# A change to a kernel

A Trainium2 kernel in raw Bass. Each change is traced through the code before it is run; then its result is given, and at the end why.

## The inputs

From the reference program:

~~~python
kernel_name = 'mk_flamingo_gated_d1_seqx_r2_a8a510'
~~~

The reference program's inputs, by name, type and shape:

~~~text
x: float32 [2, 2048, 512]
ctx_1024: float32 [2, 154, 512]
g_xattn: float32 [1]
g_ffn: float32 [1]
L0_ffn_gate_w: float32 [8, 512]
L0_ffn_expert_w: float32 [8, 512, 512]
~~~

## The kernel

This version passes the check below. Parts that the changes do not touch are left out, as marked.

~~~python
from contextlib import ExitStack
import concourse.bass as bass
from concourse import mybir
ALU = mybir.AluOpType
ACT = mybir.ActivationFunctionType
F32 = mybir.dt.float32
BF16 = mybir.dt.bfloat16
F16 = mybir.dt.float16
U32 = mybir.dt.uint32
I32 = mybir.dt.int32
AX = mybir.AxisListType
P = 128
BIG = 1e30
EPS = 1e-5
def flamingo_block(nc, x_d, ctx_d, gx_d, gf_d, gate_d, exp_d, out_d):
    B, T, C = x_d.shape
    S = ctx_d.shape[1]
    E = gate_d.shape[0]
    CH = C // P
    NT = B * T // P
    GT = 4
    NG = NT // GT
    GW = GT * P
    GB = NG // B
    ORDER = [b * GB + g for g in (0, GB - 1, 1, GB - 2) for b in range(B)]
    SM = P
    SR = S - SM
    H = S // 2
    assert S == 2 * H and GB == 4
    UNITS = [(i % B, h, ORDER[i] % GB) for i in range(NG) for h in range(2)]
    NU = len(UNITS)
    NB = 32
    W = T // NB
# ... lines 34 to 36 left out
    NS = H + NB - 1
    PAD = NB
    HP = 80
    SG = S + E
    SEG = HP + PAD
# ... lines 42 to 52 left out
    TB = NT // B
    KT = K * TB
    JT = KT + E - 1
    assert B == 2 and T >= P
# ... lines 57 to 70 left out
    G = E + 1
    x2_d = [nc.dram_tensor(f"x2_rows{b}", (T, C), F32, kind="Internal").ap() for b in range(B)]
    dist_d = nc.dram_tensor("dist_rows", (ROWS, T), F32, kind="Internal").ap()
    stop_d = nc.dram_tensor("stops", (P, NS), F32, kind="Internal").ap()
    with ExitStack() as ctx:
        def sb(name, shape, dt=F32):
            return ctx.enter_context(nc.sbuf_tensor(name, shape, dt))
        def sem(name):
            return ctx.enter_context(nc.semaphore(name))
        psum = ctx.enter_context(nc.psum_tensor("psum", [P, 8, 512], F32))
        x = sb("tokens", [P, NT, C])
        big = sb("big", [P, CH, B * T])
        xT = big
        expT = big[:, :, :].rearrange("p c n -> p (c n)").rearrange("p (e c d) -> p e c d", e=E, c=CH)
        prow = sb("prow", [P, 2 * B * T], BF16)
        pmain = prow[:, 0:B * T].rearrange("p (b t) -> p b t", b=B)
        prest = prow[:, B * T:2 * B * T].rearrange("p (b t) -> p b t", b=B)
        flat = x[:, :, :].rearrange("p t c -> p (t c)")
        half = NT * C // 2
# ... lines 90 to 116 left out
        turnm, turnr = early[:, 0:HP], early[:, HP:2 * HP]
        thirds, third = early[:, 2 * HP:2 * HP + THIRDS], early[:, 2 * HP + THIRDS:2 * HP + 2 * THIRDS]
        counting = early[:, 2 * HP + 2 * THIRDS:2 * HP + 2 * THIRDS + W1]
        lanei = sb("lane_numbers", [P, 2], U32)
        lv = sb("lane_values", [P, 16])
        (cls, size, per, base, leave, inner, edge, outer, blk, sign, offs, offj, starts, inlane, jv, jcol) = (
            lv[:, k:k + 1] for k in range(16))
# ... lines 124 to 134 left out
        gw = prow[64:64 + E, :].bitcast(F32)[:, 0:C]
        cgT = flat[0:G, dlo + DR * CS * W1:dlo + DR * CS * W1 + B * (SM + SR3)].rearrange("p (b r) -> p b r", b=B)
        assert B * (SM + SR3) <= C and dlo + DR * CS * W1 + C <= half and (2 * NS + 1) * TW // 2 + NS <= half
# ... lines 138 to 140 left out
        HT = T // 2
        ticks = sb("ticks", [P, HT], F16)
        bigtile = prow[32:32 + PAD, :].bitcast(F32)[:, 0:T]
        ident = sb("ident", [P, P])
        ones = sb("ones", [1, P])
        am = sb("am", [P, B, C])
        ar = sb("ar", [P, B, C])
        aTf = sb("aT", [P, max(B * CH * SG, C + JT * KT // 2 + K * TB * E)])
        aT = aTf[:, 0:B * CH * SG].rearrange("p (b c n) -> p b c n", b=B, c=CH)
        junk = aTf[:, 0:C]
        cst = sb("ctx_stats", [P, 2, B, 6])
        cmv = sb("ctx_moments", [P, 2, B, 2])
        aa = sb("ctx_norms", [P, 2, B])
        aam, aar = aa[:, 0, :], aa[0:SR, 1, :]
        auxs = sb("aux", [P, NT])
        sm = sb("sm", [P, B, 3, C + G], BF16)
        srs = sb("srs", [SR3, B, C + G], BF16)
        eps = sb("eps", [P, 1])
        gates = sb("gates", [P, 2])
        tgates = sb("tgates", [P, 2])
# ... lines 161 to 173 stand in the diff
        held = work[:, 2:4, :].rearrange("p k c -> p (k c)").bitcast(F16).rearrange("p (k c) -> p k c", k=2)
        stopr = work[:, 0:2, :].rearrange("p k c -> p (k c)")[:, 0:2 * (P + 160)].rearrange("p (k r) -> p k r", k=2)
        dsq, dst = work[:, 0:2, :], work[:, 2:4, :]
        gwT = sb("gwT", [P, CH, G])
        sc = sb("sc", [P, 4, NT])
        ssq, sd2 = bb, auxs
        rs2 = sb("rs2", [P, NT])
        nm2 = sb("nm2", [P, NT])
        af, rf = (a[:, :, :].rearrange("p b c -> p (b c)") for a in (am, ar))
        ug = rf[:, NT * E:NT * E + TB * G].rearrange("p (t e) -> p t e", e=G)
        logit, seen = (
            rf[:, NT * E + TB * G + k * TB * E:NT * E + TB * G + (k + 1) * TB * E]
            .rearrange("p (t e) -> p t e", e=E) for k in range(2))
        order = rf[:, NT * E + TB * G + 2 * TB * E:NT * E + TB * G + 3 * TB * E].rearrange("p (e t) -> p e t", e=E)
        tops = rf[:, NT * E + TB * G + 3 * TB * E:NT * E + TB * G + 3 * TB * E + 3 * TB].rearrange(
# ... lines 189 to 204 left out
        tilen = aTf[:, C:C + JT * KT // 2].bitcast(BF16).rearrange("p (j i) -> p j i", i=KT)
# ... lines 206 to 209 left out
        sl = NT * E + TB * G + 3 * TB * E + 3 * TB
        rests = rf[:, sl:sl + 2 * KT].rearrange("p (k i) -> p k i", k=2)
        pieces = rf[:, sl + 2 * KT:sl + 2 * KT + 3 * KT // 2].bitcast(BF16).rearrange("p (k i) -> p k i", k=3)
# ... lines 213 to 222 left out
        scale = sb("tile_shares", [P, B, JT])
        earlier = sb("earlier", [P, P], BF16)
        onesq = sb("onesq", [P, P], BF16)
        keep = aTf[:, C + JT * KT // 2:C + JT * KT // 2 + N]
        full = sb("full", [P, TB])
        tiles = sb("tiles", [P, JT])
        share = st6[:, 0:K * NT // 6 + 1, :].rearrange("p t k -> p (t k)")[:, 0:K * NT].rearrange("p (k t) -> p k t", k=K)
        xin = x[:, 0:UX, :]
        xinT = x[:, UX:2 * UX, :].rearrange("p h (c n) -> p h c n", c=CH)
        zeros = sb("zeros", [P, E])
        def yout(n):
# ... lines 234 to 236 left out
            rows = prow[:, 0:T] if k < 6 else prow[:, B * T:B * T + T]
            return rows.bitcast(F32)[:, k % 2 * C:(k % 2 + 1) * C]
# ... lines 239 to 249 left out
        lanes = stagef[:, GT * C:2 * GT * C].bitcast(BF16).rearrange("p (n i) -> p n i", i=KT)
        s_x = [sem(f"x_in{g}") for g in range(NG)]
        s_ctx = sem("ctx_in")
        s_ctr = sem("ctx_rest_in")
# ... lines 254 to 256 left out
        s_big = sem("pad_rows_set")
# ... lines 258 to 260 left out
        s_zero = sem("rest_rows_zeroed")
        s_ctxv = sem("ctx_parts")
        s_ident = sem("identity_set")
        s_cc = sem("ctx_centred")
        s_aam = sem("ctx_norms")
        s_aab = sem("ctx_norms_turned")
        s_eps = sem("eps_set")
        s_edge = sem("wave_border_set")
        s_aTp = sem("ctx_transposed")
        s_aT = sem("ctxT_copied")
        s_stat = sem("stats")
        s_std = sem("std")
# ... lines 273 to 275 left out
        s_ev = sem("squares_by_token")
# ... lines 277 to 287 left out
        s_code = sem("codes_laid")
# ... lines 289 to 295 left out
        s_w = [sem(f"expert_in{i}") for i in range(2)]
# ... lines 297 to 301 left out
        s_gt2 = sem("gate_turned")
        s_gwc = sem("gateT_copied")
# ... lines 304 to 351 left out
        s_out = [sem(f"tokens_stored{g}") for g in range(NG)]
# ... lines 353 to 355 left out
        exp_v = exp_d.rearrange("e (k p) c -> e p k c", p=P)
        def seg(b, h):
            return PAD + (2 * b + h) * SEG
        def skewed(b, h, s0, n):
            row = seg(b, h) - (NB - 1) + s0
            at = dist_d[row:row + n, (NB - 1) * W:NB * W]
            return bass.AP(at.tensor, at.offset, [[T - W, NB], [T, n], [1, W]])
        def tile_of(t):
            return x[:, bass.ds(t, 1), :].rearrange("p o c -> p (o c)")
        def column_of(a, t, j):
            return a[:, bass.ds(t, 1), j:j + 1].rearrange("p o c -> p (o c)")
# ... lines 367 to 373 stand in the diff
        RING = (4, 5, 0, 1, 2, 3)
        AR = len(RING)
        SQUARED = [[], [], [16, 17], [18, 19], [20, 21, 22], [23, 24, 25], [26, 27], [28, 29, 30], [31]]
        SCALED = [[], [16, 17], [18, 19], [20, 21, 22], [23, 24, 25], [26, 27, 28], [29, 30, 31]]
        ALIGNED = [[], [18, 19], [20, 21, 22], [23, 24, 25], [26, 27, 28], [29, 30, 31]]
        LATE = (4, 5, 4, 5, 4, 5, 6, 4, 5, 6, 4, 5, 6, 4, 5, 6)
        COUNTS = (7, 6)
        def bank(t):
            return RING[t % AR] if t < TB else LATE[t - TB]
# ... lines 383 to 388 stand in the diff
            for k in range(2 * B + 1):
                sp.dma_start(dist_d[k * SEG:k * SEG + PAD, :], bigtile[:, :]).then_inc(s_pad, 16)
            def distances_out(u):
                b, h, g = UNITS[u]
                at = (GB - 1 - g if h else g) * GW
                sp.wait_ge(s_dd, u + 1)
                sp.dma_start(dist_d[seg(b, h):seg(b, h) + HP, at:at + GW], dst[0:HP, u % 2, :]).then_inc(s_do[u % 2], 16)
            def chunk(k):
                n = min(CS, NS - k * CS)
                units = NU // 2 if k == 0 else NU
                for i in range(2):
                    sp.wait_ge(s_do[i], 16 * (units // 2))
                if k >= DR:
                    sp.wait_ge(s_row, (k - DR + 1) * CS)
                for h in range(2):
                    for b in range(B):
                        q = (2 * h + b) * NB
                        sp.dma_start(dring[q:q + NB, k % DR, 0:n, 1:W1], skewed(b, h, k * CS, n)).then_inc(
                            s_dr[k % DR], 16)
            for u in range(NU // 2):
                distances_out(u)
            sp.wait_ge(s_pad, 16 * (2 * B + 1))
            sp.wait_ge(s_tr, CH * (NG - 1))
            sp.wait_ge(s_stat, GT * (NG - 1))
            chunk(0)
            for u in range(NU // 2, NU):
# ... lines 415 to 417 left out
            sp.wait_ge(s_fill, len(FILLS))
            for g in range(GB):
                sp.dma_start(x[:, GT * g:GT * g + GT, :], x_v[g]).then_inc(s_x[g], 16)
            sp.wait_ge(s_stop, 2)
            sp.dma_start(stop_d[:, :], stops[:, :]).then_inc(s_so, 16)
            sp.wait_ge(s_so, 16)
            for h in range(2):
                for b in range(B):
                    q = (2 * h + b) * NB
                    at = stop_d[q:q + 1, 0 if h else NB - 1:NS]
                    sp.dma_start(stopr[q:q + NB, 0, h * H:(h + 1) * H],
                                 bass.AP(at.tensor, at.offset, [[NS + 1 if h else NS - 1, NB], [1, H]])).then_inc(s_si, 16)
            for g in (GB, GB + 1):
                sp.dma_start(x[:, GT * g:GT * g + GT, :], x_v[g]).then_inc(s_x[g], 16)
            def x2_out(t):
                b = t // TB
                sp.wait_ge(s_xn2, t + 1)
                sp.dma_start(x2_d[b][(t % TB) * P:(t % TB + 1) * P, :], x2[:, t % NX, :]).then_inc(s_x2[t % NX], 16)
            for t in range(TB):
                x2_out(t)
            sp.wait_ge(s_xi[1], 16)
            for g in (2, 3):
                sp.dma_start(out_v[g], x[:, GT * g:GT * g + GT, :]).then_inc(s_out[g], 16)
            sp.wait_ge(s_invs, 1)
            for g in (GB + 2, GB + 3):
                sp.dma_start(x[:, GT * g:GT * g + GT, :], x_v[g]).then_inc(s_x[g], 16)
            for t in range(TB, NT):
                x2_out(t)
            for g in range(GB, NG):
                sp.wait_ge(s_x1, GT * (g + 1))
                sp.dma_start(out_v[g], x[:, GT * g:GT * g + GT, :]).then_inc(s_out[g], 16)
        @block.gpsimd
        def _(pool):
            nc.gpsimd.memset(ar[0:SR3, :, :], 0.0).then_inc(s_zero, 1)
            nc.gpsimd.memset(ident[:, :], 0.0).then_inc(s_pc, 1)
# ... lines 453 to 458 stand in the diff
            nc.gpsimd.memset(zeros[:, :], 0.0).then_inc(s_const, 1)
            nc.gpsimd.memset(onesq[:, :], 1.0).then_inc(s_pc, 1)
            nc.gpsimd.iota(lanei[:, 0:1], [[0, 1]], base=0, channel_multiplier=1).then_inc(s_const, 1)
            nc.gpsimd.iota(counting[:, :], [[1, W + 1]], base=1, channel_multiplier=0,
                           allow_small_or_imprecise_dtypes=True).then_inc(s_const, 1)
            nc.gpsimd.iota(thirds[:, :], [[-3, THIRDS]], base=0, channel_multiplier=1,
# ... lines 465 to 474 left out
            nc.gpsimd.affine_select(out=turnm[:, :], in_=turnm[:, :], compare_op=ALU.not_equal, fill=1.0,
                                    base=1 - S, pattern=[[1, HP]], channel_multiplier=1).then_inc(s_const, 1)
            nc.gpsimd.affine_select(out=turnr[:, :], in_=turnr[:, :], compare_op=ALU.not_equal, fill=1.0,
                                    base=1 - SR, pattern=[[1, HP]], channel_multiplier=1).then_inc(s_const, 1)
# ... lines 479 to 490 left out
                                    pattern=[[1, P]], channel_multiplier=-1).then_inc(s_const, 1)
            nc.gpsimd.iota(ticks[:, :], [[1, HT]], base=0, channel_multiplier=0,
                           allow_small_or_imprecise_dtypes=True).then_inc(s_late, 1)
            nc.gpsimd.iota(numbers[:, :, :], [[0, K], [P, TB]], base=0, channel_multiplier=1,
                           allow_small_or_imprecise_dtypes=True).then_inc(s_late, 1)
            nc.gpsimd.iota(down[:, :], [[-1, E]], base=E, channel_multiplier=0,
# ... lines 497 to 503 stand in the diff
                n += 1
                pool.wait_ge(s_ctxv, n)
                for p0, p1 in (((0, SR3),), ((32, 64), (64, SR3)), ((64, SR3),))[k]:
                    nc.gpsimd.tensor_copy(srs[p0:p1, :, 0:C], ar[p0:p1, :, :]).then_inc(s_ctxv, 1)
                    n += 1
                    pool.wait_ge(s_ctxv, n)
                if k < 2:
                    p0 = (0, 64)[k]
                    nc.gpsimd.tensor_tensor(am[:, :, :], am[:, :, :], sm[:, :, k, 0:C], ALU.subtract).then_inc(s_ctxv, 1)
                    pool.wait_ge(s_ctxv, n + 1)
                    nc.gpsimd.tensor_tensor(ar[p0:SR3, :, :], ar[p0:SR3, :, :], srs[p0:SR3, :, 0:C],
                                            ALU.subtract).then_inc(s_ctxv, 1)
# ... lines 516 to 520 left out
            pool.wait_ge(s_tr, CH * NG)
            pool.wait_ge(s_stat, NT)
# ... lines 523 to 530 left out
            nc.gpsimd.memset(cgT[:, :, SM:SM + SR3], 0.0).then_inc(s_cgw, 1)
# ... lines 532 to 540 left out
            for k in range(3):
                nc.gpsimd.tensor_copy(sm[:, :, k, C:C + G], cgx[:, :, :]).then_inc(s_cgp, 1)
                n += 1
                pool.wait_ge(s_cgp, n)
                for p0, p1 in (((0, SR3),), ((32, 64), (64, SR3)), ((64, SR3),))[k]:
                    nc.gpsimd.tensor_copy(srs[p0:p1, :, C:C + G], cgr[p0:p1, :, :]).then_inc(s_cgp, 1)
                    n += 1
                    pool.wait_ge(s_cgp, n)
                if k < 2:
                    p0 = (0, 64)[k]
                    nc.gpsimd.tensor_tensor(cgx[:, :, :], cgx[:, :, :], sm[:, :, k, C:C + G],
                                            ALU.subtract).then_inc(s_cgp, 1)
                    pool.wait_ge(s_cgp, n + 1)
                    nc.gpsimd.tensor_tensor(cgr[p0:SR3, :, :], cgr[p0:SR3, :, :], srs[p0:SR3, :, C:C + G],
                                            ALU.subtract).then_inc(s_cgp, 1)
                    n += 2
                    pool.wait_ge(s_cgp, n)
            for i in range(2):
                pool.wait_ge(s_do[i], 16 * (NU // 2))
# ... lines 560 to 602 left out
                pool.wait_ge(s_add[b], 16 * JT)
        @block.vector
        def _(v):
            chain = [0]
            def link(ins):
                chain[0] += 1
                ins.then_inc(s_vc, 1)
# ... lines 610 to 616 stand in the diff
                for k in range(3):
                    v.memset(mring[:, k, 0:1], BIG)
                link(v.memset(rring[:, RR - 1, :], BIG))
                link(v.tensor_scalar(rring[:, RR - 1, 0:1], edge, -1.0, BIG, ALU.mult, ALU.add))
                link(v.memset(inner, 1.0))
                v.memset(outer, 0.0)
                v.memset(sign[0:P // 2, :], 1.0)
                v.memset(sign[P // 2:P, :], -1.0)
                v.memset(offj[0:P // 2, :], 0.0)
                link(v.memset(offj[P // 2:P, :], float(T - 1)))
                v.memset(side[:, :], 0.0)
                for q in range(2 * B):
                    v.memset(inner[q * NB:q * NB + 1, :], 0.0)
                    link(v.memset(outer[q * NB:q * NB + 1, :], BIG))
                for q in range(2 * B):
                    b = q % B
                    v.memset(side[q * NB:(q + 1) * NB, b:b + 1], 1.0)
            def ctx_centred(r):
                a = am if r == 0 else ar[0:SR3, :, :]
# ... lines 636 to 638 left out
                else:
                    v.wait_ge(s_ctr, 48)
                for b in range(B):
                    ins = v.bn_stats(cst[0:n, r, b, :], a[:, b, :])
                link(ins)
                for b in range(B):
                    ins = v.bn_aggr(cmv[0:n, r, b, :], cst[0:n, r, b, :])
                link(ins)
                for b in range(B):
                    ins = v.tensor_scalar(ctxc[0:n, 2 * r + b, :], a[:, b, :], cmv[0:n, r, b, 0:1], None, ALU.subtract)
                ins.then_inc(s_cc, 1)
# ... lines 650 to 675 stand in the diff
                    t = GT * g + k
                    got = psum[:, 4 + k // 2, k % 2 * SG:(k % 2 + 1) * SG]
# ... lines 678 to 700 stand in the diff
            link(v.tensor_reduce(cls, third[:, :], AX.X, ALU.add))
            link(v.scalar_tensor_tensor(cls, cls, -3.0, thirds[:, 0:1], ALU.mult, ALU.add))
            link(v.tensor_scalar(cls, cls, 3.0, None, ALU.add))
            link(v.tensor_scalar(leave, cls, 2.0, None, ALU.is_equal))
            link(v.tensor_tensor(size, cls, leave, ALU.add))
            link(v.tensor_scalar(size, size, 1.0, 0.5, ALU.add, ALU.mult))
            link(v.scalar_tensor_tensor(leave, leave, -6.0, cls, ALU.mult, ALU.add))
            link(v.tensor_scalar(leave, leave, 1.0, CODE / 2, ALU.add, ALU.mult))
            link(v.tensor_scalar(base, size, CODE, None, ALU.mult))
            link(v.reciprocal(per, size))
            link(v.tensor_scalar(lanei[:, 1:2], lanei[:, 0:1], NB - 1, None, ALU.bitwise_and))
            link(v.tensor_copy(blk, lanei[:, 1:2]))
            link(v.tensor_scalar(blk, blk, -float(W), float(W * (NB - 1)), ALU.mult, ALU.add))
            link(v.tensor_scalar(offs, blk, -2.0, None, ALU.add))
            link(v.scalar_tensor_tensor(offs, offs, sign, offj, ALU.mult, ALU.add))
            v.memset(codes[:, 0:1], 0.0)
            link(v.tensor_scalar(codes[:, 1:W1 + 1], counting[:, :], CODE, size, ALU.add, ALU.mult))
            link(v.tensor_scalar(col2[:, :], counting[:, 0:W], blk, 2.0, ALU.add, ALU.mult))
            for k, f in enumerate((1.0, -0.5, -4.0 * W)):
                ins = v.tensor_scalar(eye[:, k, :], ident[:, :], f, None, ALU.mult)
# ... lines 721 to 728 stand in the diff
            link(v.tensor_scalar(dedge, dedge, edge, None, ALU.add))
            for s in range(NS):
                up = rring[:, (s - 1) % RR, :]
                own = rring[:, s % RR, :]
                if s >= 1:
                    v.wait_ge(s_row, s)
# ... lines 735 to 741 left out
                if s - RR >= H - 1:
                    v.wait_ge(s_mk, s - RR - (H - 1) + 1)
# ... lines 744 to 754 left out
            def fill(i):
                s0, s1 = FILLS[i]
                v.wait_ge(s_tabc, -(-s1 // CS))
                cells = slice(s0 * TW, s1 * TW)
# ... lines 759 to 764 left out
            hl = slice(0, P // 2)
# ... lines 766 to 793 left out
            v.tensor_scalar(bests[:, n2:2 * n2].rearrange("p (b q) -> p b q", b=B), spread(joint[:, 0:1], [[1, B], [0, NB]]),
                            -1.0, float(T), ALU.mult, ALU.add).then_inc(s_join, 1)
# ... lines 796 to 799 left out
            link(v.tensor_tensor(jv, starts, blk, ALU.subtract))
            link(v.tensor_scalar(inlane, jv, 0.0, None, ALU.is_ge))
            link(v.scalar_tensor_tensor(inlane, jv, float(W), inlane, ALU.is_lt, ALU.mult))
# ... lines 803 to 807 left out
            v.tensor_scalar(itab[:, H:NS, TW - 1], last[:, 0:NB - 1], jv, base, ALU.mult, ALU.add)
# ... lines 809 to 821 left out
            link(v.tensor_scalar(y, owns, per, CODE, ALU.mult, ALU.subtract))
            v.tensor_scalar(ok, y, 0.0, None, ALU.is_gt)
            link(v.tensor_scalar(z, y, sign, offs, ALU.mult, ALU.add))
            link(v.scalar_tensor_tensor(ok, y, float(W1), ok, ALU.is_le, ALU.mult))
            v.tensor_tensor(stops[0:P // 2, :], z[0:P // 2, :], ok[0:P // 2, :], ALU.mult).then_inc(s_stop, 1)
            v.tensor_tensor(stops[P // 2:P, :][:, ::-1], z[P // 2:P, :], ok[P // 2:P, :], ALU.mult).then_inc(s_stop, 1)
            hi = slice(P // 2, P)
            v.wait_ge(s_si, 16 * 2 * B)
            v.tensor_copy(stopr[hl, 1, 0:H - 1], stopr[hl, 0, 1:H])
            v.tensor_copy(stopr[hl, 1, H - 1:H], jcol[hl, :])
            v.tensor_copy(stopr[hi, 1, H + 1:S], stopr[hi, 0, H:S - 1])
            link(v.tensor_copy(stopr[hi, 1, H:H + 1], jcol[hi, :]))
            for k in range(2):
                ins = v.tensor_copy(stopr[:, k, 160:160 + SR3].rearrange("p (j r) -> p j r", j=3)[:, :, 0:SR],
                                    spread(stopr[:, k, SM:SM + 1], [[0, 3], [1, SR]]))
# ... lines 837 to 843 left out
            link(v.tensor_scalar(limits[:, 1, :, :, :], limits[:, 0, :, :, :], float(HT), None, ALU.subtract))
            def cells(b, half, between=lambda: None):
                n = 2 * (2 * b + half)
                cols = slice(half * HT, (half + 1) * HT)
# ... lines 848 to 871 left out
            def scales(b):
                ts = slice(b * TB, (b + 1) * TB)
                v.wait_ge(s_sd2, b + 1)
                lnk(v.reciprocal(rs2[:, ts], sd2[:, ts]))
                v.tensor_tensor(sc[:, 0, ts], sc[:, 0, ts], rs2[:, ts], ALU.mult).then_inc(s_dif, 1)
            def choose(b, between=lambda: None):
                ts = slice(b * TB, (b + 1) * TB)
                v.wait_ge(s_u, TB * (b + 1))
                v.wait_ge(s_xgs, 2 * NG)
# ... lines 881 to 884 left out
                v.scalar_tensor_tensor(nm2[:, ts], ug[:, :, E], -1.0, mv[:, ts, 0], ALU.mult,
                                       ALU.subtract).then_inc(s_m2, 1)
                marks = hot[:, :].rearrange("p (e k t) -> p k e t", e=E, k=K)
                across = [[1, TB], [0, E]]
                for k in range(K):
# ... lines 890 to 896 left out
                    if k == 0:
                        lnk(mark)
                        lnk(v.scalar_tensor_tensor(logit[:, :, :], marks[:, 0, :, :].rearrange("p e t -> p t e"), -BIG, logit[:, :, :],
# ... lines 900 to 903 left out
                lnk(v.tensor_tensor(sc[:, 0, ts], tops[:, 1, :], tops[:, 0, :], ALU.subtract))
            def place_choices(b):
# ... lines 906 to 908 left out
                v.tensor_tensor(place, upto, total, ALU.subtract).then_inc(s_gt, 1)
# ... lines 910 to 915 left out
                lnk(v.tensor_tensor(tbeg[:, :], tend[:, :], ntl, ALU.subtract))
                lnk(v.tensor_tensor(place, place, before, ALU.add))
                lnk(v.scalar_tensor_tensor(place.rearrange("p (e n) -> p e n", e=E),
                                           spread(tbeg[:, 0:1], [[1, E], [0, KT]]), float(P),
# ... lines 920 to 931 left out
            def own_tiles(b):
# ... lines 933 to 935 left out
                lnk(v.tensor_scalar(owner, owner, float(E - 1), None, ALU.min))
# ... lines 937 to 952 left out
            def pads(b):
                v.wait_ge(s_rank, b + 1)
                place_e = padpos[:, 0:E]
                lnk(v.scalar_tensor_tensor(place_e, ntl, -float(P), spread(upto[:, KT - 1:KT], [[KT, E]]),
                                           ALU.mult, ALU.add))
                lnk(v.scalar_tensor_tensor(place_e, place_e, float(P), psum[:, 7, 2 * P:2 * P + E], ALU.add, ALU.add))
                v.tensor_copy(padpos[:, E:LAST], lane[:, :])
                lnk(v.scalar_tensor_tensor(place_e, inl[:, :], float(2 * P), place_e, ALU.mult, ALU.add))
# ... lines 961 to 966 left out
            def lay_shares(b):
                ts = slice(b * TB, (b + 1) * TB)
# ... lines 969 to 971 left out
                lnk(v.reciprocal(sc[:, 3, ts], sc[:, 2, ts]))
# ... lines 973 to 979 left out
                lnk(v.tensor_tensor(left[0], part, split[0], ALU.subtract))
                lnk(v.tensor_copy(split[1], left[0]))
                lnk(v.tensor_tensor(left[1], left[0], split[1], ALU.subtract))
# ... lines 983 to 988 left out
            def ids(b):
                v.wait_ge(s_inv, b + 1)
                v.tensor_copy(gids[:, b, :], psum[:, 7, 0:JT])
                v.tensor_scalar(aids[:, b, :], psum[:, 7, 0:JT], float(b * T), None, ALU.add).then_inc(s_ids, 1)
            def shares_by_tile(b):
                v.wait_ge(s_invs, b + 1)
                v.tensor_reduce(scale[:, b, :], psum[:, 7, P:P + PARTS * JT].rearrange("p (s j) -> p j s", s=PARTS),
# ... lines 996 to 1026 left out
                add_context(t)
            ids(1)
            for t in (29, 30, 31):
                add_context(t)
            scales(1)
            lay_shares(1)
            shares_by_tile(1)
# ... lines 1034 to 1043 stand in the diff
                g = ORDER[i]
                act.wait_ge(s_stat, GT * (i + 1))
                if i == 0:
# ... lines 1047 to 1052 stand in the diff
                lo, cnt = (0, SM) if r == 0 else (SM, SR)
                got = psum[:, AT[n], 0:CH * cnt].rearrange("p (c i) -> p c i", c=CH)
                if r == 0:
                    nc.scalar.mul(aT[:, b, :, 0:H], got[:, :, 0:H], -2.0)
                nc.scalar.mul(aT[:, b, :, S + H - lo - cnt:S + H - max(lo, H)][:, :, ::-1],
                              got[:, :, max(lo, H) - lo:cnt], -2.0).then_inc(s_aT, 1)
            def context_norms_turned():
                act.wait_ge(s_aab, 1)
                nc.scalar.copy(aab[0:HP, :], psum[0:HP, 7, P:P + B]).then_inc(s_aab, 1)
            def gate_centred():
                act.wait_ge(s_gin, 16)
                nc.scalar.activation(dst[64:64 + E, 1, :], gw[:, :], ACT.Copy, scale=-1.0 / C,
# ... lines 1065 to 1067 left out
            def gate_turned():
                act.wait_ge(s_gt2, 1)
                got = psum[:, 6, P:P + CH * E].rearrange("p (c e) -> p c e", c=CH)
                for b in range(B):
                    nc.scalar.copy(aT[:, b, :, S:SG], got).then_inc(s_gwc, 1)
                nc.scalar.copy(gwT[:, :, 0:E], got).then_inc(s_gwc, 1)
            def copy(i, c):
                g = ORDER[i]
                act.wait_ge(s_tr, CH * i + c + 1)
                nc.scalar.copy(xT[:, c, g * GW:(g + 1) * GW], psum[:, TR[c], :]).then_inc(s_tra, 1)
            def distances(u):
                b, h, g = UNITS[u]
                act.wait_ge(s_d2, u + 1)
                if h:
# ... lines 1082 to 1088 stand in the diff
                    act.wait_ge(s_do[u % 2], 16 * (u // 2))
# ... lines 1090 to 1115 stand in the diff
                    act.wait_ge(s_lane, 1)
                n0, n1 = k * (NS + 1) // 4, (k + 1) * (NS + 1) // 4
                nc.scalar.copy(words[:, n0:n1, 0:W1 + 1], bass.AP(codes[:, :].tensor, codes[:, :].offset,
                                                                  [codes[:, :].ap[0], [0, n1 - n0], [1, W1 + 1]])).then_inc(
# ... lines 1120 to 1129 stand in the diff
                act.wait_ge(s_cgw, 1)
                got = psum[0:G, 3, 0:B * S]
                nc.scalar.mul(cgT[:, :, 0:SM], got.rearrange("p (b r) -> p b r", b=B)[:, :, 0:SM],
                              tgates[0:G, 0:1]).then_inc(s_cgc, 1)
                for b in range(B):
                    rest = psum[0:G, 3, b * S + SM:b * S + SM + 1]
                    nc.scalar.mul(cgT[:, b, SM:SM + SR3].rearrange("p (k r) -> p k r", k=3)[:, :, 0:SR],
                                  bass.AP(rest.tensor, rest.offset, [rest.ap[0], [0, 3], [1, SR]]),
# ... lines 1138 to 1145 left out
            def expert_in(n):
                act.wait_ge(s_wt, n + 1)
                nc.scalar.copy(expT[:, n // CH, n % CH, :], psum[:, n % 2, :]).then_inc(s_wc, 1)
            def table(c):
                s0, s1 = c * CS, min((c + 1) * CS, NS)
                act.wait_ge(s_tabp, c + 1)
                nc.scalar.activation(itab[:, s0:s1, 2:W + 2],
                                     psum[:, 5 + c % 2, 0:(s1 - s0) * W].rearrange("p (s w) -> p s w", w=W),
                                     ACT.Relu, scale=size).then_inc(s_tabc, 1)
            def keep_last(s):
                m = s - (H - 1)
# ... lines 1157 to 1163 left out
            for c in range(NC):
                for s in range(max(H - 1, c * CS), min(NS, (c + 1) * CS)):
# ... lines 1166 to 1171 left out
                if c < E:
                    for n in range(CH):
                        expert_in(CH * c + n)
                    if c + 2 < E:
                        act.wait_ge(s_wt, CH * (c + 1))
                        act.dma_start(stage[:, c % 2, :, :], exp_v[c + 2]).then_inc(s_w[c % 2], 16)
            def lane_numbers():
                nc.scalar.copy(lanes[:, :, :], bass.AP(stripe[:, :].tensor, stripe[:, :].offset,
# ... lines 1180 to 1182 left out
            def squares(t):
# ... lines 1184 to 1188 left out
                nc.scalar.activation(junk, x[:, t, :], ACT.Square, bias=nm2[:, t:t + 1],
                                     accum_out=ssq[:, t:t + 1]).then_inc(s_sq, 1)
            def root(b):
                ts = slice(b * TB, (b + 1) * TB)
                act.wait_ge(s_sq, (b + 1) * TB)
                nc.scalar.activation(sd2[:, ts], ssq[:, ts], ACT.Sqrt, scale=1.0 / C,
# ... lines 1195 to 1201 left out
            def members_turned(b):
                act.wait_ge(s_oneh, b + 1)
                nc.scalar.copy(members_by_slot(b), sets_of(b)[:, SETS - 1, :, :].rearrange("p j i -> p i j")).then_inc(s_mem, 1)
            def shares(b):
                act.wait_ge(s_dif, b + 1)
                ts = slice(b * TB, (b + 1) * TB)
# ... lines 1208 to 1221 left out
            def copy_in(n):
# ... lines 1223 to 1225 left out
                nc.scalar.copy(xinT[:, n % UX, :, :].rearrange("p c n -> p (c n)"), psum[:, n % UP, :]).then_inc(s_yc, 1)
            def copy_out(n):
# ... lines 1228 to 1234 left out
                nc.scalar.mul(yout(n), psum[:, UP + n % UP, :], scale[:, b, j:j + 1]).then_inc(s_ye, 1)
# ... lines 1236 to 1249 left out
                    act.wait_ge(s_invs, 1)
                    lane_numbers()
                if n == len(SQUARED) - 1:
                    shares(1)
        @block.tensor
        def _(pe):
# ... lines 1256 to 1261 stand in the diff
                                              ident[0:cnt, 0:cnt])
                ins.then_inc(s_aTp, 1)
# ... lines 1264 to 1274 stand in the diff
                ins.then_inc(s_gt2, 1)
            def transposes(i):
                g = ORDER[i]
                pe.wait_ge(s_x[g], 16)
                for c in range(CH):
                    if i:
                        pe.wait_ge(s_tra, CH * (i - 1) + c + 1)
                    for k in range(GT):
                        ins = nc.tensor.transpose(psum[:, TR[c], k * P:(k + 1) * P],
                                                  x[:, GT * g + k, c * P:(c + 1) * P], ident[:, :])
                    ins.then_inc(s_tr, 1)
            def products(i):
                b, at = ORDER[i] // GB, ORDER[i] * GW
                pe.wait_ge(s_tra, CH * (i + 1))
                for k in range(GT):
                    if i and k % 2 == 0:
                        pe.wait_ge(s_ev, GT * (i - 1) + k + 2)
                        pe.wait_ge(s_xgs, 2 * (i - 1) + k // 2 + 1)
                    to = psum[:, 4 + k // 2, k % 2 * SG:(k % 2 + 1) * SG]
                    for c in range(CH):
                        ins = nc.tensor.matmul(to, xT[:, c, at + k * P:at + (k + 1) * P], aT[:, b, c, :],
                                               start=(c == 0), stop=(c == CH - 1))
                    ins.then_inc(s_d1, 1)
# ... lines 1298 to 1323 stand in the diff
            turned_back(NG - 1)
            def expert_turn(n):
                e, c = n // CH, n % CH
                if c == 0:
                    pe.wait_ge(s_w[e % 2], 16 * (e // 2 + 1))
                if n >= 2:
                    pe.wait_ge(s_wc, n - 1)
                for k in range(GT):
                    ins = nc.tensor.transpose(psum[:, n % 2, k * P:(k + 1) * P],
                                              stage[:, e % 2, k, c * P:(c + 1) * P], ident[:, :])
# ... lines 1334 to 1346 left out
            def keep_last(s):
                m = s - (H - 1)
                pe.wait_ge(s_mk, m + 1)
                nc.tensor.matmul(psum[0:P // 2, 4, 0:W], ident[:, 0:P // 2], mrow[:, m % MR, :],
# ... lines 1351 to 1353 left out
            def ctx_gate():
                pe.wait_ge(s_late, 4)
                for b in range(B):
                    for h in range(2):
                        for c in range(CH):
                            rows = aT[:, b, c, 0:H] if h == 0 else aT[:, b, c, H:S][:, ::-1]
                            ins = nc.tensor.matmul(psum[0:G, 3, b * S + h * H:b * S + (h + 1) * H], gwT[:, c, :], rows,
                                                   start=(c == 0), stop=(c == CH - 1))
                ins.then_inc(s_cg, 1)
            def ctx_gate_turn():
                pe.wait_ge(s_cgc, 3)
                for b in range(B):
                    nc.tensor.transpose(psum[:, 3, 320 + b * G:320 + (b + 1) * G], cgT[:, b, 0:SM], ident[0:G, 0:G])
                    ins = nc.tensor.transpose(psum[0:SR3, 3, 352 + b * G:352 + (b + 1) * G], cgT[:, b, SM:SM + SR3],
                                              ident[0:G, 0:G])
                ins.then_inc(s_cg, 1)
            pe.wait_ge(s_dq, NU)
            pe.wait_ge(s_xgs, 2 * NG)
            pe.wait_ge(s_lane, 1)
            for c in range(NC):
                for s in range(max(H - 1, c * CS), min(NS, (c + 1) * CS)):
# ... lines 1375 to 1380 left out
                if c < E:
                    for n in range(CH):
                        expert_turn(CH * c + n)
            pe.wait_ge(s_best, 1)
            nc.tensor.transpose(psum[0:1, 4, P:P + 2 * NB], best[0:P // 2, 0:1], ident[0:P // 2, 0:P // 2])
            nc.tensor.transpose(psum[0:1, 4, P + 2 * NB:P + 4 * NB], best[0:P // 2, 1:2],
                                ident[0:P // 2, 0:P // 2]).then_inc(s_bestp, 1)
# ... lines 1388 to 1398 left out
            pe.wait_ge(s_wc, CH * E)
            def gated(t):
# ... lines 1401 to 1405 left out
                cols = slice((t % TB) * P, (t % TB + 1) * P)
                to = (t % TB) * 3 * G
                nc.tensor.matmul(psum[:, 6, to:to + 3 * G].rearrange("p (j e) -> p j e", e=G), pmain[:, b, cols],
                                 sm[:, b, :, C:C + G], start=True, stop=False)
                nc.tensor.matmul(psum[:, 6, to:to + G], prest[0:SR3, b, cols], srs[:, b, C:C + G],
                                 start=False, stop=True).then_inc(s_u, 1)
            def align(t):
# ... lines 1413 to 1419 left out
                cols = slice((t % TB) * P, (t % TB + 1) * P)
                for j in range(3):
                    nc.tensor.matmul(psum[:, bank(t), :], pmain[:, b, cols], sm[:, b, j, 0:C],
                                     start=(j == 0), stop=False)
                nc.tensor.matmul(psum[:, bank(t), :], prest[0:SR3, b, cols], srs[:, b, 0:C],
# ... lines 1425 to 1465 left out
            def turn(n):
# ... lines 1467 to 1469 left out
                for c in range(CH):
                    ins = nc.tensor.transpose(psum[:, n % UP, c * P:(c + 1) * P], xin[:, n % UX, c * P:(c + 1) * P],
                                              ident[:, :])
# ... lines 1473 to 1478 left out
            def expert(n, own):
# ... lines 1480 to 1482 left out
                for c in range(CH):
                    ins = nc.tensor.matmul(psum[:, UP + n % UP, :], xinT[:, n % UX, c, :],
                                           expT[:, bass.ds(own, 1), c, :].rearrange("p o d -> p (o d)"),
                                           start=(c == 0), stop=(c == CH - 1))
# ... lines 1487 to 1490 left out
            for t in range(TB + TB // 2, NT):
# ... lines 1492 to 1531 left out
~~~

## The check

Each version is built for the chip and then run in the instruction-level simulator with its race detector on. The run must end, and the outputs must be finite and agree with the reference within bounds. A version can fail by a data race, a semaphore race, a deadlock, NaN or inf, wrong values, a read of memory that it has not written, or a refusal by the build. The simulator fills memory that was never written with NaN and refuses most reads of bytes that still belong to an earlier tile.

## Change 1, to the kernel above

~~~diff
--- before.py
+++ after.py
@@ -161,13 +161,13 @@
         stagef = sb("stage", [P, 2 * GT * C])
         stage = stagef[:, :].rearrange("p (h k c) -> p h k c", h=2, k=GT)
         ctxc = stage[:, 0, :, :]
-        sq = stagef[:, GT * C:GT * C + 2 * GT * SG].rearrange("p (r k n) -> p r k n", r=2, k=GT)
+        sq = prow[:, B * T:2 * B * T].bitcast(F32)[:, 0:2 * GT * SG].rearrange("p (r k n) -> p r k n", r=2, k=GT)
         x2 = stagef[:, :].rearrange("p (n c) -> p n c", c=C)
         st6 = sb("st6", [P, NT, 6])
         mv = sb("mv", [P, NT, 2])
-        std = sb("std", [P, NT])
-        rstd = sb("rstd", [P, NT])
-        bb = sb("bb", [P, NT])
+        roots2 = sb("roots", [P, 2, NT])
+        inverse = sb("inverse_roots", [P, 2, NT])
+        std, rstd, bb = roots2[:, 0, :], inverse[:, 0, :], inverse[:, 1, :]
         xgs = sb("x_gate", [P, NT, E])
         work = sb("work", [P, 4, GW])
         tmpq = work[:, 2, 0:3 * NS].rearrange("p (k s) -> p k s", k=3)
@@ -367,7 +367,8 @@
         left = [min(q + 1, NB - 1) for q in range(NB)]
         right = [max(q - 1, 0) for q in range(NB)]
         CONSTS = 15
-        AHEADS = 4
+        AHEADS = 5
+        WARM = 10
         TR = (0, 1, 2, 3)
         AT = (4, 5, 6, 7)
         CG_AT = 0
@@ -383,6 +384,10 @@
         @block.sync
         def _(sp):
             sp.dma_start(am[:, :, :], ctx_d[:, 0:SM, :].rearrange("b p c -> p b c")).then_inc(s_ctx, 16)
+            sp.wait_ge(s_zero, 1)
+            for k in range(3):
+                sp.dma_start(ar[32 * k:32 * k + SR, :, :],
+                             ctx_d[:, SM:S, :].rearrange("b p c -> p b c")).then_inc(s_ctr, 16)
             for g in ORDER:
                 sp.dma_start(x[:, GT * g:GT * g + GT, :], x_v[g]).then_inc(s_x[g], 16)
             sp.wait_ge(s_big, 1)
@@ -453,6 +458,10 @@
             pool.wait_ge(s_pc, 1)
             nc.gpsimd.affine_select(out=ident[:, :], in_=ident[:, :], compare_op=ALU.not_equal, fill=1.0, base=0,
                                     pattern=[[-1, P]], channel_multiplier=1).then_inc(s_ident, 1)
+            pool.wait_ge(s_cc, 1)
+            pool.wait_ge(s_ident, 1)
+            nc.gpsimd.memset(bigtile[:, :], BIG).then_inc(s_big, 1)
+            pool.wait_ge(s_big, 1)
             for a in (turnm, turnr, flips, last):
                 nc.gpsimd.memset(a[:, :], 0.0).then_inc(s_pc, 1)
             nc.gpsimd.memset(ones[:, :], 1.0).then_inc(s_const, 1)
@@ -497,7 +506,6 @@
                            allow_small_or_imprecise_dtypes=True).then_inc(s_late, 1)
             nc.gpsimd.memset(gwT[:, :, E], 1.0 / C).then_inc(s_late, 1)
             pool.wait_ge(s_cc, 2)
-            pool.wait_ge(s_aam, 1)
             n = 0
             for k in range(3):
                 nc.gpsimd.tensor_copy(sm[:, :, k, 0:C], am[:, :, :]).then_inc(s_ctxv, 1)
@@ -610,7 +618,6 @@
                 v.wait_ge(s_vc, chain[0])
             v.memset(eps[:, :], EPS).then_inc(s_eps, 1)
             def borders():
-                v.memset(bigtile[:, :], BIG).then_inc(s_big, 1)
                 link(v.memset(edge, BIG))
                 for q in range(2 * B):
                     link(v.memset(edge[q * NB:q * NB + NB - 1, :], 0.0))
@@ -650,26 +657,20 @@
             def ctx_norms():
                 link(v.tensor_tensor(aa[:, :, :], cmv[:, :, :, 0], cmv[:, :, :, 0], ALU.mult))
                 link(v.tensor_tensor(aa[:, :, :], aa[:, :, :], cmv[:, :, :, 1], ALU.add))
-                v.tensor_scalar(aa[:, :, :], aa[:, :, :], float(C), None, ALU.mult).then_inc(s_aam, 1)
+                v.tensor_scalar(aa[:, :, :], aa[:, :, :], float(C), float(C), ALU.mult, ALU.add).then_inc(s_aam, 1)
             def stats(i):
                 g = ORDER[i]
-                sl = slice(GT * g, GT * g + GT)
                 v.wait_ge(s_x[g], 16)
                 for k in range(GT):
                     ins = v.bn_stats(st6[:, GT * g + k, :], x[:, GT * g + k, :])
                 link(ins)
                 for k in range(GT):
-                    ins = v.bn_aggr(mv[:, GT * g + k, :], st6[:, GT * g + k, :])
-                    ins.then_inc(s_stat, 1)
-                v.wait_ge(s_stat, GT * (i + 1))
-                link(v.tensor_scalar(bb[:, sl], mv[:, sl, 1], EPS, None, ALU.add))
-                link(v.reciprocal(bb[:, sl], bb[:, sl]))
-                link(v.tensor_scalar(bb[:, sl], bb[:, sl], -float(C) * EPS, float(C), ALU.mult, ALU.add))
+                    v.bn_aggr(mv[:, GT * g + k, :], st6[:, GT * g + k, :]).then_inc(s_stat, 1)
             def squares_by_token(i):
                 g = ORDER[i]
                 sl = slice(GT * g, GT * g + GT)
-                v.wait_ge(s_std, i + 1)
-                link(v.reciprocal(rstd[:, sl], std[:, sl]))
+                v.wait_ge(s_std, 2 * (i + 1))
+                link(v.reciprocal(inverse[:, :, sl], roots2[:, :, sl]))
                 if i >= 2:
                     v.wait_ge(s_d2, 2 * (i - 1))
                 for k in range(GT):
@@ -678,23 +679,22 @@
                     if k % 2 == 0:
                         v.wait_ge(s_d1, GT * i + k + 2)
                     v.tensor_scalar(sq[:, i % 2, k, :], got, rstd[:, t:t + 1], bb[:, t:t + 1],
-                                    ALU.mult, ALU.add).then_inc(s_ev, 1)
+                                    ALU.mult, ALU.subtract).then_inc(s_ev, 1)
                     if k % 2:
                         v.tensor_copy(xgs[:, t - 1:t + 1, :],
                                       psum[:, 4 + k // 2, 0:2 * SG].rearrange("p (k n) -> p k n", n=SG)[:, :, S:SG]).then_inc(
                             s_xgs, 1)
             link(v.memset(cmv[:, :, :, :], 0.0))
+            borders()
             ctx_centred(0)
             ctx_centred(1)
             ctx_norms()
             for i in range(2):
                 stats(i)
-            borders()
-            stats(2)
             for i in range(AHEADS):
                 squares_by_token(i)
-                if i + 3 < NG:
-                    stats(i + 3)
+                if i + 2 < NG:
+                    stats(i + 2)
             v.wait_ge(s_const, CONSTS)
             v.tensor_copy(columns[:, :], counting[:, 1:W1])
             link(v.tensor_scalar(third[:, :], thirds[:, :], 0.0, None, ALU.is_ge))
@@ -721,8 +721,8 @@
             ins.then_inc(s_lane, 1)
             for i in range(AHEADS, NG):
                 squares_by_token(i)
-                if i + 3 < NG:
-                    stats(i + 3)
+                if i + 2 < NG:
+                    stats(i + 2)
             dedge = flat[:, dlo:dlo + DR * CS * W1].rearrange("p (n w) -> p n w", w=W1)[:, :, 0]
             v.wait_ge(s_tr, CH * NG)
             link(v.memset(dedge, 0.0))
@@ -1034,10 +1034,6 @@
         @block.scalar
         def _(act):
             act.dma_start(gw[:, :], gate_d).then_inc(s_gin, 16)
-            act.wait_ge(s_zero, 1)
-            for k in range(3):
-                act.dma_start(ar[32 * k:32 * k + SR, :, :],
-                              ctx_d[:, SM:S, :].rearrange("b p c -> p b c")).then_inc(s_ctr, 16)
             act.dma_start(gates[:, 0:1], bass.AP(gx_d.tensor, gx_d.offset, [[0, P], [1, 1]])).then_inc(s_gates, 16)
             act.dma_start(gates[:, 1:2], bass.AP(gf_d.tensor, gf_d.offset, [[0, P], [1, 1]])).then_inc(s_gates, 16)
             def roots(i):
@@ -1047,6 +1043,9 @@
                     act.wait_ge(s_eps, 1)
                 nc.scalar.activation(std[:, GT * g:GT * g + GT], mv[:, GT * g:GT * g + GT, 1], ACT.Sqrt,
                                      bias=eps[:, 0:1]).then_inc(s_std, 1)
+                act.wait_ge(s_std, 2 * i + 1)
+                nc.scalar.activation(roots2[:, 1, GT * g:GT * g + GT], std[:, GT * g:GT * g + GT], ACT.Square,
+                                     scale=(C * EPS) ** -0.5).then_inc(s_std, 1)
             def context_turned(n):
                 b, r = n % B, n // B
                 act.wait_ge(s_aTp, n + 1)
@@ -1082,7 +1081,7 @@
                     act.wait_ge(s_aab, 2)
                 if u >= 2:
                     act.wait_ge(s_dd, u - 1)
-                nc.scalar.activation(dsq[0:HP, u % 2, :], psum[0:HP, 6 + u % 2, :], ACT.Relu,
+                nc.scalar.activation(dsq[0:HP, u % 2, :], psum[0:HP, u % 2 if u >= NU - 2 else 6 + u % 2, :], ACT.Relu,
                                      bias=(aab if h else aam)[0:HP, b:b + 1]).then_inc(s_dq, 1)
                 act.wait_ge(s_dq, u + 1)
                 if u >= 2:
@@ -1090,26 +1089,28 @@
                 to = dst[0:HP, u % 2, :]
                 nc.scalar.activation(to[:, ::-1] if h else to, dsq[0:HP, u % 2, :], ACT.Sqrt).then_inc(s_dd, 1)
             gate_centred()
-            roots(0)
+            gate_turned()
             for n in range(B):
                 context_turned(n)
             for c in range(CH):
                 copy(0, c)
             for n in range(B, 2 * B):
                 context_turned(n)
-            roots(1)
-            for i in range(1, NG):
+            for c in range(CH):
+                copy(1, c)
+            roots(0)
+            context_norms_turned()
+            for i in range(2, NG):
                 for c in range(CH):
                     copy(i, c)
-                if i == 1:
-                    gate_turned()
-                    context_norms_turned()
-                if i + 1 < NG:
-                    roots(i + 1)
-                if i >= 2:
-                    for h in range(2):
-                        distances(2 * (i - 2) + h)
-            act.dma_start(stage[:, 0, :, :], exp_v[0]).then_inc(s_w[0], 16)
+                roots(i - 1)
+                if i == 2:
+                    act.wait_ge(s_aTp, 2 * B)
+                    for e in range(2):
+                        act.dma_start(stage[:, e, :, :], exp_v[e]).then_inc(s_w[e], 16)
+                for h in range(2):
+                    distances(2 * (i - 2) + h)
+            roots(NG - 1)
             def codes_laid(k):
                 if k == 0:
                     act.wait_ge(s_stat, NT)
@@ -1120,10 +1121,7 @@
                     s_code, 1)
             for u in range(NU - 4, NU):
                 distances(u)
-                if u == NU - 3:
-                    codes_laid(0)
-            act.dma_start(stage[:, 1, :, :], exp_v[1]).then_inc(s_w[1], 16)
-            for k in range(1, 4):
+            for k in range(4):
                 codes_laid(k)
             def ctx_gate():
                 act.wait_ge(s_cg, 1)
@@ -1256,6 +1254,8 @@
             def context(n):
                 b, r = n % B, n // B
                 pe.wait_ge(s_cc, r + 1)
+                if n == B:
+                    pe.wait_ge(s_gwc, B + 1)
                 cnt = SM if r == 0 else SR
                 for c in range(CH):
                     ins = nc.tensor.transpose(psum[:, AT[n], c * cnt:(c + 1) * cnt], ctxc[0:cnt, n, c * P:(c + 1) * P],
@@ -1264,11 +1264,11 @@
             def context_norms():
                 pe.wait_ge(s_const, CONSTS)
                 pe.wait_ge(s_aam, 1)
+                pe.wait_ge(s_aT, 2 * B)
                 nc.tensor.matmul(psum[0:HP, 7, P:P + B], turnm[:, :], aam, start=True, stop=False)
                 nc.tensor.matmul(psum[0:HP, 7, P:P + B], turnr[0:SR, :], aar, start=False, stop=True).then_inc(s_aab, 1)
             def gate():
                 pe.wait_ge(s_gc, 2)
-                pe.wait_ge(s_aT, 2 * B)
                 for k in range(CH):
                     ins = nc.tensor.transpose(psum[:, 6, P + k * E:P + (k + 1) * E], gw[:, k * P:(k + 1) * P],
                                               ident[64:64 + E, 64:64 + E])
@@ -1298,26 +1298,30 @@
             def turned_back(i):
                 pe.wait_ge(s_ev, GT * (i + 1))
                 for h in range(2):
-                    if i:
+                    if 0 < i < NG - 1:
                         pe.wait_ge(s_dq, 2 * (i - 1) + h + 1)
                     for k in range(GT):
-                        ins = nc.tensor.transpose(psum[0:HP, 6 + h, k * P:(k + 1) * P], sq[:, i % 2, k, h * H:h * H + HP],
+                        ins = nc.tensor.transpose(psum[0:HP, h if i == NG - 1 else 6 + h, k * P:(k + 1) * P], sq[:, i % 2, k, h * H:h * H + HP],
                                                   ident[:, :])
                     ins.then_inc(s_d2, 1)
             pe.wait_ge(s_ident, 1)
+            for _ in range(WARM):
+                nc.tensor.matmul(psum[:, 3, 0:P], ident[:, :], ident[:, :], start=True, stop=True)
+            gate()
             for n in range(B):
                 context(n)
             transposes(0)
             for n in range(B, 2 * B):
                 context(n)
             transposes(1)
-            gate()
-            context_norms()
-            pe.wait_ge(s_gwc, B + 1)
-            pe.wait_ge(s_aab, 2)
+            pe.wait_ge(s_aT, 2 * B)
             for i in range(NG):
                 products(i)
-                if i:
+                if i == 0:
+                    context_norms()
+                else:
+                    if i == 1:
+                        pe.wait_ge(s_aab, 2)
                     turned_back(i - 1)
                 if i + 2 < NG:
                     transposes(i + 2)
~~~

### Trace

1. Hunks in order.
- `sq` moves from the second half of `stagef` to the second half of `prow`, bitcast to F32. `std`, `rstd` and `bb` become rows of `roots2` and `inverse`.
- `AHEADS` goes 4 to 5; `WARM = 10` is new.
- The `ar` loads move from the ACT queue to SP, behind `s_zero`.
- Pool memsets `bigtile` after `s_cc` 1. Its `s_aam` wait goes.
- `borders` loses `bigtile` and runs earlier. `ctx_norms` adds C. `stats` loses the `bb` arithmetic.
- `squares_by_token` waits `s_std` 2(i+1), takes one reciprocal over both rows and subtracts `bb`.
- `roots` gains a Square. `distances` reads bank 0 or 1 for the last two units.
- The ACT order changes: gate first, expert loads at i == 2, `codes_laid` last.
- On PE: warm matmuls into bank 3, `gate` first, `context_norms` after `products(0)`, and the last `turned_back` into banks 0 and 1.

2. Arithmetic. The old value was rstd·got + C − C·EPS/(var+EPS), plus aa. In the new code `scale=(C * EPS) ** -0.5` inside Square gives std²/(C·EPS), whose reciprocal is C·EPS/(var+EPS). That is subtracted, and `float(C), ALU.mult, ALU.add` puts C into aa. For h = 1, aa passes through `turnm` and `turnr`. Their fills sit at j = S−1−p and j = SR−1−p, so each output row takes exactly one aa entry and C is added once. The formula is the same up to rounding.

3. Does the new `sq` overlap `gw` or `bigtile`? With B = 2, `bigtile` is T floats = 2T bf16 columns = 0:B·T, and `gw` also starts at column 0 and spans 2C bf16 columns. `sq` begins at B·T. NG = 8 gives NT = 32 and B·T = 4096, so 2048 floats are available. `sq` needs 8·SG, and two SG blocks share a 512-column bank, so SG ≤ 256 and it fits. `prest` holds the same bytes, but its operands come from the stops, after the whole distance phase. Where `early` lives is left out, so overlap with it cannot be read from the page.

4. Reuse of `sq` slots. At i = 2 the wait `s_d2` 2 covers `turned_back(0)`; at i = 7 the wait is 12, covering `turned_back(5)`. The slot distance is right.

5. `stage` halves. `ctxc` is half 0. `act.wait_ge(s_aTp, 2 * B)` follows every context transpose, and those waited on `s_cc`, so neither the vector writes nor the PE reads remain. Half 1 no longer holds `sq`. `s_w[0]` and `s_w[1]` each get one 16, as `expert_turn` expects.

6. Early PE and ACT order, and bank 6. PE: warm, `gate` (after `s_gc` 2), contexts 0 and 1 in banks 4 and 5, `transposes(0)`, then context 2 in bank 6 after `s_gwc` B+1 = 3. ACT: `gate_centred`, then `gate_turned` waits `s_gt2` from `gate` and makes three copies, so the wait is met and bank 6 has been read. `copy(0, c)` follows `transposes(0)`, contexts 2 and 3 follow, then `copy(1)` frees `roots(0)`. No cycle. The same `s_gwc` wait covers the E columns of `aT` before `products(0)`.

7. Bank 7. `context_norms` waits `s_aT` 4, so context 3 has been read there. `turned_back(0)` at i == 1 waits `s_aab` 2, after ACT's copy. ACT reaches that copy after `roots(0)`, which needs only `s_stat` 4. Closed. The `aam` bias reaches ACT through PE: `s_aam`, then `turned_back(0)`, then `s_d2` 1.

8. Steady-state deadlock check.
- i = 1: `products(1)` needs `s_ev` 2, hence `squares_by_token(0)`, hence `s_std` 2; `roots(0)` is already past. `transposes(2)` needed `copy(1)` and its own token load.
- ACT i = 2: `copy(2)` needs `transposes(2)`; `roots(1)` needs `s_stat` 8, done before the vector loop; `distances(0)` needs `turned_back(0)`.
- Middle, i = 4: `squares_by_token(4)` needs `s_std` 10, which `roots(4)` gives at ACT i = 5 after `copy(5)`. `transposes(5)` is issued at PE i = 3. `stats(4)` came after squares 2.
- SP `chunk(0)` needs `s_stat` 28: `stats(6)`, after squares 4. Units 0–7 are out by ACT i = 5. `distances(10)` needs units 8 and 9 out, which follow `chunk(0)`. Still acyclic.
- End: `roots(7)` needs `stats(7)`, issued after squares 5, whose `s_std` 12 comes from ACT i = 6. `distances(10)` and `(11)` need `turned_back(5)`, at PE i = 6.

9. Banks 0 and 1 at the end. `turned_back(7)` skips the `s_dq` wait. The transposed tokens there were read by `copy(7)`, and `products(7)` waits `s_tra` 32. Units 14 and 15 read `u % 2`, which equals h. `expert_turn(0)` writes bank 0 only after `pe.wait_ge(s_dq, NU)`. Closed.

10. Warm matmuls write bank 3 repeatedly, then `transposes(0)` does. No other engine touches the bank yet. The Trainium skill's PSUM page says matmuls start and complete in program order.

11. Pool. `s_cc` 1 needs `am` only. SP's `s_zero` is raised by Pool's first instruction, so `ctx_centred(1)` gets 48. `s_big` 1 comes from Pool, and SP waits it before the pad stores. Without `s_aam`, is `am` still read when Pool subtracts in place? `ctx_norms` reads only `cmv`. Both centrings end in `s_cc`; the increment sits on the b = 1 instruction, and the skill calls the VectorE queue strict FIFO. PE already consumes the b = 0 rows on that count.

12. `s_std` counts. Only ACT raises it in the printed lines. ACT waits 2i+1 before the Square that rereads `std`, and the vector waits for both. The joint reciprocal is linked before the scalars are used. The removed `s_stat` wait stood before vector arithmetic that is also gone; ACT waits `s_stat` itself before reading `mv`, and the vector's later read of `mv` in `choose` comes behind `s_std`.

13. `borders` earlier. The homes of `mring` and `rring` are left out. Its old place already overlapped PE reads of `ctxc`, token loads and Pool reads of `am`, so none of those can be shared safely. The vector constants block only moves later; its readers wait `s_lane`.

14. Weighing. Every printed wait has its producer, and each bank handover closes. The riskiest new access is `turned_back(7)` into banks 0 and 1, closed by `pe.wait_ge(s_tra, CH * (i + 1))` before it and `pe.wait_ge(s_dq, NU)` after it. What remains is a hidden alias of the second half of `prow`, or a hidden `s_std` count. The forecast is a pass.

Verdict before the run: it passes the check (chance of passing: 82 in 100).

### Result

The version passed the check. It also gave the right result on a Trainium2 chip.

## Why change 1 passed

A near version failed with a data race:

~~~text
RaceCondition: Serialization hazard (Pool instruction with Q7 core 2 writing SBUF partitions 32-47 then Pool instruction with Q7 core 0 writing SBUF partitions 32-47): the earlier instruction is Pool instruction #8 and engine Pool is only synchronized with Pool instructions through #6 when the current instruction issues; two Q7 cores both reading, or both writing, the same 16 SBUF partitions at the same time can corrupt data and hang the Pool engine (seen on trn2 hardware). Make the Pool engine wait for the earlier instruction's completion before it issues the current one.
Earlier instruction:
[cut]
~~~

From that version to this one:

~~~diff
--- before.py
+++ after.py
@@ -460,5 +460,7 @@
                                     pattern=[[-1, P]], channel_multiplier=1).then_inc(s_ident, 1)
             pool.wait_ge(s_cc, 1)
+            pool.wait_ge(s_ident, 1)
             nc.gpsimd.memset(bigtile[:, :], BIG).then_inc(s_big, 1)
+            pool.wait_ge(s_big, 1)
             for a in (turnm, turnr, flips, last):
                 nc.gpsimd.memset(a[:, :], 0.0).then_inc(s_pc, 1)
~~~

The change puts `nc.gpsimd.memset(bigtile[:, :], BIG)` on the Pool queue, and that is where it could most easily have broken. `bigtile` is `prow[32:32 + PAD, :]` with PAD = 32, so it starts at partition 32. The Q7 cores are counted from the operand's start partition, so core 0 writes partitions 32-47 of it. In an operand that starts at partition 0, such as `ident`, core 2 writes those partitions.

Without a wait, one core can still be at work on an earlier Pool instruction while another enters the same 16 partitions. The near version's message names exactly this: core 2, then core 0, both writing partitions 32-47, with Pool synchronized only through #6 and the earlier instruction #8. That the pair is the `ident` `affine_select` and the `bigtile` memset is likely; the listing is cut.

The near version lacks two lines. `pool.wait_ge(s_ident, 1)` makes Pool wait for the `affine_select` before the memset. `pool.wait_ge(s_big, 1)` does the same between the memset and the following `nc.gpsimd.memset(a[:, :], 0.0)` loop. The rule comes from the message; the GPSIMD page supports its core: consecutive Pool instructions are no barrier between Q7 cores.

The trace in hindsight. The forecast was right, but the deciding hazard was never examined. Step 11 treats Pool only for `s_cc`, `s_zero`, `s_big` and the dropped `s_aam`. It reads `s_big` as SP's wait and does not mention `pool.wait_ge(s_ident, 1)` or Pool's own `pool.wait_ge(s_big, 1)`, the lines that order a partition-32 memset against its Pool neighbours. Two details are off, and neither changes the outcome: in step 8 `distances(10)` needs only unit 8 out, since `act.wait_ge(s_do[u % 2], 16 * (u // 2))` counts units of one parity and unit 9 gates `distances(11)`; in step 7 `roots(0)` also waits `s_eps` 1, not `s_stat` 4 alone. Step 14 calls the last `turned_back` into banks 0 and 1 the riskiest access; its closing lines hold, but the near version's run shows the Pool memset was a real risk. Steps 3 and 13 rested partly on left-out lines, and step 12 on the printed `s_std` lines only; the pass settles those doubts for the simulator.

To carry over. When a memset moves to the Pool queue and its operand starts at a partition other than 0, map its Q7 cores from that start and check for a completion wait against the Pool instructions before and after it that touch the same 16 partitions.
